# A change to a kernel

A Trainium2 kernel in raw Bass. Each change is traced through the code before it is run; then its result is given, and at the end why.

## The inputs

From the reference program:

~~~python
kernel_name = 'mk_conv_seq_d1_conv_nchw256_3f3193'
_drawn_inputs = setup_inputs
def setup_inputs(seed: int = 0):
    np.random.seed(seed)
    _w = jnp.asarray
    def _rec_inputs():
        import jax
        import jax.numpy as jnp
        _gk = jax.random.key(seed)
        x = -0.0002023 + 1 * jax.random.normal(jax.random.fold_in(_gk, 1), (32, 256, 28, 28), jnp.float32)
        return x
    x = _rec_inputs()
    def _L0_conv_setup():
        import jax, jax.numpy as jnp
        import numpy as np
        KH = KW = 9
        PAD = KH // 2
        NUM_LEVELS = 2
        ANG_LEVELS = 6
        FACBASE = 2
        NBINS = NUM_LEVELS * ANG_LEVELS
        BH, BW = (4, 3)
        EPS = 1e-05
        DN = ('NCHW', 'OIHW', 'NCHW')
        def _logpolar_masks():
            masks = np.zeros((NBINS, 1, KH, KW), np.float32)
            cy, cx = (KH // 2, KW // 2)
            two_pi = 2.0 * np.pi
            for i in range(KH):
                for j in range(KW):
                    dy, dx = (i - cy, j - cx)
                    r = np.hypot(dy, dx)
                    if r < 1.0:
                        continue
                    lev = int(np.floor(np.log(r) / np.log(FACBASE)))
                    lev = min(max(lev, 0), NUM_LEVELS - 1)
                    th = np.arctan2(dy, dx) % two_pi
                    ang = min(int(th / (two_pi / ANG_LEVELS)), ANG_LEVELS - 1)
                    masks[lev * ANG_LEVELS + ang, 0, i, j] = 1.0
            cnt = masks.sum(axis=(1, 2, 3), keepdims=True)
            return masks / np.maximum(cnt, 1.0)
        _MASKS = _logpolar_masks()
        def log_pooling(x):
            B, C, H, W = x.shape
            k = jnp.asarray(_MASKS, dtype=x.dtype)
            y = jax.lax.conv_general_dilated(x.reshape(B * C, 1, H, W), k, (1, 1), [(PAD, PAD), (PAD, PAD)], dimension_numbers=DN)
            y = y.reshape(B, C, BH, BW, H, W)
            y = y.transpose(0, 1, 4, 2, 5, 3)
            return y.reshape(B, C, BH * H, BW * W)
        key = jax.random.key(seed)
        ks = jax.random.split(key, 4)
        B, C, H, W = (32, 256, 28, 28)
        return {'x': jax.random.normal(ks[0], (B, C, H, W), jnp.float32), 'w_conv1': jax.random.normal(ks[1], (C, C, BH, BW), jnp.float32) * 0.02, 'w_center': jax.random.normal(ks[2], (C, C, 1, 1), jnp.float32) * 0.05, 'b_center': jax.random.normal(ks[3], (C,), jnp.float32) * 0.01, 'gamma': jnp.ones((C,), jnp.float32), 'beta': jnp.zeros((C,), jnp.float32)}
    _L0_conv_all = _L0_conv_setup()
    _L0_conv_in = {k: v for k, v in _L0_conv_all.items() if k in ('w_conv1', 'w_center', 'b_center', 'gamma', 'beta', )}
    del _L0_conv_all
    return {
        "x": x,
        "L0_conv_w_conv1": _L0_conv_in["w_conv1"],
        "L0_conv_w_center": _L0_conv_in["w_center"],
        "L0_conv_b_center": _L0_conv_in["b_center"],
        "L0_conv_gamma": _L0_conv_in["gamma"],
        "L0_conv_beta": _L0_conv_in["beta"],
    }
def setup_inputs(seed=0):
    import zlib
    import numpy as np
    out = dict(_drawn_inputs(seed))
    spreads = {'L0_conv_gamma': (1.0, 0.2), 'L0_conv_beta': (0.0, 0.1)}
    factors = {}
    for name, (base, spread) in spreads.items():
        noise = np.random.default_rng([zlib.crc32(name.encode()), seed]).standard_normal(out[name].shape)
        drawn = base * np.exp(spread * noise) if base else spread * noise
        out[name] = jnp.asarray(drawn.astype(out[name].dtype))
    for name, factor in factors.items():
        out[name] = (out[name] * factor).astype(out[name].dtype)
    return out
~~~

## The kernel

This version passes the check below.

~~~python
from contextlib import ExitStack
import concourse.bass as bass
import numpy as np
from concourse import mybir
def conv_bn_relu_program(nc, x, w_bins, w_center, b_center, gamma, beta, out, y_dram):
    F32 = mybir.dt.float32
    F32R = mybir.dt.float32r
    ALU = mybir.AluOpType
    ACT = mybir.ActivationFunctionType
    AXIS_X = mybir.AxisListType.X
    IMAGES, CHANNELS, H, W = x.shape
    P = 128
    CH = CHANNELS // P
    HW = H * W
    U = W // 2
    HALF = U * H
    EPS = 1e-5
    PAIRS = IMAGES // 2
    CENTER, BELOW, BELOW_LEFT, ABOVE, ABOVE_RIGHT, PAIR_BELOW, PAIR_ABOVE, RIGHT, LEFT, FIRST_POOLED = range(10)
    PLANES = [((0, H), (2, W)),
              ((0, H), (0, W - 2)),
              ((0, H), (0, W - 2)),
              ((0, H), (2, W)),
              ((0, H - 2), (0, W)),
              ((2, H), (0, W))]
    POOLED = len(PLANES)
    PLANE = H * (W - 2)
    TAPS = FIRST_POOLED + POOLED
    GROUPS = [(0, 3, 1.0, 0), (3, 5, -1.0, 0), (5, 7, 1.0, 0),
              (7, 9, 1.0 / 2, 1), (9, 11, 1.0 / 14, 2), (11, 15, 1.0 / 11, 3)]
    GROUP_OF_POOLED = {0: 4, 2: 5}
    LOADS = [(1, 0, 4), (7, 4, 2), (9, 6, 2), (11, 8, 4)]
    SPLIT_SLOTS = 6
    SUM_SLOTS = 4
    RING, LATE, LATEST = 2, 2, 3
    TAIL = 1 + RING + LATE + LATEST + LATE
    ROUNDS, REST = divmod(IMAGES, TAIL)
    BANKS = [[0, 2], [4, 0]]
    SHARED = [0, 1]
    COMMON = 6
    x_img = x.rearrange("n (p c) h w -> n p c (h w)", p=P)
    out_img = out.rearrange("n (p c) h w -> n p (c h w)", p=P)
    w_bins_v = w_bins.rearrange("(p c) k o -> p c k o", p=P)
    w_center_v = w_center.rearrange("(p c) o -> p c o", p=P)
    ctx = ExitStack()
    with ctx:
        def sb(name, shape, dt=F32):
            return ctx.enter_context(nc.sbuf_tensor(name, shape, dt))
        def sem(name):
            return ctx.enter_context(nc.semaphore(name))
        with ExitStack() as weights:
            w_hi, w_lo = [], []
            for c in range(CH):
                for kind, split in (("hi", w_hi), ("lo", w_lo)):
                    split.append(weights.enter_context(
                        nc.sbuf_tensor(f"w_{kind}{c}", [P, TAPS, CHANNELS], F32R)))
        late = sb("late", [P, CH * LATE, TAPS * CHANNELS])
        with ExitStack() as pieces:
            pieces_size = [0]
            def piece_of(name, shape):
                pieces_size[0] += -(-int(np.prod(shape[1:])) // 8) * 8
                return pieces.enter_context(nc.sbuf_tensor(name, shape, F32))
            x_pad = piece_of("x_pad", [P, W + 4, H + 2])
            row2 = piece_of("row2", [P, W + 3, H + 8])
            row3 = piece_of("row3", [P, W + 2, H + 3])
            row3v = piece_of("row3v", [P, W + 2, H + 5])
            box3 = piece_of("box3", [P, W + 2, H + 4])
            box4 = piece_of("box4", [P, W + 2, H + 3])
            ends = piece_of("ends", [P, W, H + 4])
            pooled = piece_of("pooled", [P, SUM_SLOTS, PLANE])
        latest = sb("latest", [P, pieces_size[0]])[:, 0:LATEST * 2 * CH * HW]\
            .rearrange("p (d b c f) -> p d b c f", d=LATEST, b=2, c=CH)
        x_stage = sb("x_stage", [P, CH, HW])
        x_hi = sb("x_hi", [P, CH, W, H + 2], F32R)
        x_lo = sb("x_lo", [P, CH, W, H + 2], F32R)
        d_hi = sb("d_hi", [P, W + 1, H + 2], F32R)
        d_lo = sb("d_lo", [P, W + 1, H + 2], F32R)
        v_hi = sb("v_hi", [P, W, H + 1], F32R)
        v_lo = sb("v_lo", [P, W, H + 1], F32R)
        def over_slots(first, rows, cols):
            flat = pooled[:, :, :].rearrange("p a f -> p (a f)")
            return flat[:, first * PLANE:first * PLANE + rows * cols].rearrange("p (w h) -> p w h", h=cols)
        d_sum = [over_slots(2 * c, W + 1, H) for c in range(CH)]
        v_sum = [over_slots(2 - 2 * c, W, H + 1) for c in range(CH)]
        pooled_hi = sb("pooled_hi", [P, SPLIT_SLOTS, PLANE], F32R)
        pooled_lo = sb("pooled_lo", [P, SPLIT_SLOTS, PLANE], F32R)
        common = sb("common", [P, CH, U, H])
        y_stage = sb("y_stage", [P, CH, HW])
        w_stage = sb("w_stage", [P, CH, TAPS, CHANNELS])
        ring = w_stage[:, :, :, :].rearrange("p c k o -> p (c k o)")[:, 0:RING * 2 * CH * HW]\
            .rearrange("p (d b c f) -> p d b c f", d=RING, b=2, c=CH)
        def late_slot(k):
            both = late[:, k, 0:2 * CH * HW].rearrange("p (b c f) -> p b c f", b=2, c=CH)
            return both[:, 0], both[:, 1]
        slots = [(y_stage, x_stage)] + [(ring[:, d, 0], ring[:, d, 1]) for d in range(RING)]\
            + [late_slot(k) for k in range(LATE)] + [(latest[:, k, 0], latest[:, k, 1]) for k in range(LATEST)]\
            + [late_slot(LATE + k) for k in range(LATE)]
        pivot_stats = sb("pivot_stats", [P, CH, 2, 6])
        pivot_moments = sb("pivot_moments", [P, CH, 2])
        minus_pivot = sb("minus_pivot", [P, CH])
        sums = sb("sums", [P, 2, CH, IMAGES])
        totals = sb("totals", [P, 2, CH])
        square = sb("square", [P, CH])
        mean = sb("mean", [P, CH])
        bias = sb("bias", [P, CH])
        gam = sb("gam", [P, CH])
        bet = sb("bet", [P, CH])
        var = sb("var", [P, CH])
        std = sb("std", [P, CH])
        rstd = sb("rstd", [P, CH])
        newton = sb("newton", [P, CH])
        bn_scale = sb("bn_scale", [P, CH])
        bn_shift = sb("bn_shift", [P, CH])
        acc = ctx.enter_context(nc.psum_tensor("acc", [P, 8, 512], F32))
        params_loaded = sem("params_loaded")
        w_loaded = [[sem(f"w_loaded{c}{g}") for g in range(len(LOADS))] for c in range(CH)]
        w_pairs_ready = sem("w_pairs_ready")
        w_hi_ready = sem("w_hi_ready")
        w_lo_ready = sem("w_lo_ready")
        borders_zeroed = sem("borders_zeroed")
        x_loaded = [sem(f"x_loaded{c}") for c in range(CH)]
        x_pad_ready = sem("x_pad_ready")
        x_hi_ready = sem("x_hi_ready")
        x_lo_ready = sem("x_lo_ready")
        d_sum_ready = sem("d_sum_ready")
        d_hi_ready = sem("d_hi_ready")
        d_lo_ready = sem("d_lo_ready")
        windows_done = sem("windows_done")
        v_sum_ready = sem("v_sum_ready")
        v_hi_ready = sem("v_hi_ready")
        v_lo_ready = sem("v_lo_ready")
        row2_ready = sem("row2_ready")
        row3_ready = sem("row3_ready")
        row3v_ready = sem("row3v_ready")
        box3_ready = sem("box3_ready")
        box4_ready = sem("box4_ready")
        ends_ready = sem("ends_ready")
        pooled_ready = sem("pooled_ready")
        pooled_hi_ready = sem("pooled_hi_ready")
        pooled_lo_ready = sem("pooled_lo_ready")
        pooled_done = sem("pooled_done")
        common_copied = sem("common_copied")
        banks_taken = sem("banks_taken")
        pivot_ready = sem("pivot_ready")
        y_measured = sem("y_measured")
        y_saved = sem("y_saved")
        bn_chain = sem("bn_chain")
        var_ready = sem("var_ready")
        std_ready = sem("std_ready")
        bn_ready = sem("bn_ready")
        tail_loaded = [sem(f"tail_loaded{d}") for d in range(TAIL)]
        scaled = sem("scaled")
        relu_done = sem("relu_done")
        stored = [sem(f"stored{d}") for d in range(TAIL)]
        BORDERS = 18
        KINDS = 2
        MOMENTS = KINDS * CH
        BANKS_FREE = 3
        COMMON_FREE = 1
        def wait_from_one(engine, semaphore, count):
            if isinstance(count, int) and count <= 0:
                return
            engine.wait_ge(semaphore, count)
        def plane_size(m):
            (h0, h1), (w0, w1) = PLANES[m]
            return (h1 - h0) * (w1 - w0)
        def tail_image(round_, d):
            return TAIL * round_ + d - 1
        block = ctx.enter_context(nc.Block())
        @block.gpsimd
        def _(pool):
            n = 0
            for edge in (std[:, :], x_pad[:, 0:2, :], x_pad[:, W + 2:W + 4, :], x_pad[:, 2:W + 2, 0:H + 2:H + 1],
                         x_hi[:, 0, :, 0:H + 2:H + 1], x_lo[:, 0, :, 0:H + 2:H + 1],
                         x_hi[:, 1, :, 0:H + 2:H + 1], x_lo[:, 1, :, 0:H + 2:H + 1],
                         d_hi[:, :, 0:H + 2:H + 1], d_lo[:, :, 0:H + 2:H + 1],
                         row2[:, :, :],
                         row3[:, :, 0:1], row3[:, :, H + 1:H + 3],
                         row3v[:, :, 0:2], row3v[:, :, H + 3:H + 5],
                         box3[:, :, 0:H + 4:H + 3],
                         ends[:, :, 0:2], ends[:, :, H + 2:H + 4]):
                if edge.dtype == F32R:
                    edge = edge.bitcast(F32)
                nc.gpsimd.memset(edge, 0.0).then_inc(borders_zeroed, 1)
                n += 1
            assert n == BORDERS
        @block.sync
        def _(sp):
            def load_set(image, c):
                sp.dma_start(x_stage[:, c],
                             x_img[bass.ds(image, 1), :, c].rearrange("n p f -> p (n f)"))\
                    .then_inc(x_loaded[c], 16)
            def load_weights(c):
                sp.dma_start(w_stage[:, c, CENTER, :], w_center_v[:, c, :]).then_inc(w_loaded[c][0], 16)
                for g, (tap, first, count) in enumerate(LOADS):
                    sp.dma_start(w_stage[:, c, tap:tap + count, :], w_bins_v[:, c, first:first + count, :])\
                        .then_inc(w_loaded[c][g], 16)
            def image_steps(image, first=False, last=False):
                if not last:
                    for c in range(CH):
                        sp.wait_ge(x_lo_ready, 2 * image + c + 1)
                        load_set(image + 1, c)
                if not first:
                    sp.wait_ge(banks_taken, 2 * image + BANKS_FREE)
                    sp.dma_start(y_dram[bass.ds(image - 1, 1)].rearrange("n p f -> p (n f)"),
                                 y_stage[:, :, :].rearrange("p c f -> p (c f)")).then_inc(y_saved, 16)
            def tail_load(round_, d):
                y_slot, x_slot = slots[d]
                image = tail_image(round_, d)
                sp.dma_start(y_slot[:, :, :].rearrange("p c f -> p (c f)"),
                             y_dram[bass.ds(image, 1)].rearrange("n p f -> p (n f)"))\
                    .then_inc(tail_loaded[d], 16)
                sp.dma_start(x_slot[:, :, :].rearrange("p c f -> p (c f)"),
                             x_img[bass.ds(image, 1)].rearrange("n p c f -> p (n c f)"))\
                    .then_inc(tail_loaded[d], 16)
            def reload(round_, d):
                sp.wait_ge(stored[d], 16 * round_)
                tail_load(round_, d)
            load_set(0, 0)
            load_weights(0)
            load_set(0, 1)
            load_weights(1)
            for dst, src in ((bias, b_center), (gam, gamma), (bet, beta)):
                sp.dma_start(dst[:, :], src).then_inc(params_loaded, 16)
            image_steps(0, first=True)
            with sp.Fori(1, IMAGES - 1) as image:
                image_steps(image)
            sp.wait_ge(y_saved, 16 * TAIL)
            sp.wait_ge(w_lo_ready, CH * len(GROUPS))
            for d in range(1, 1 + RING):
                tail_load(0, d)
            image_steps(IMAGES - 1, last=True)
            sp.wait_ge(pooled_done, POOLED * (2 * IMAGES - 1))
            for d in range(1 + RING, 1 + RING + LATE):
                tail_load(0, d)
            sp.wait_ge(pooled_lo_ready, 2 * POOLED * IMAGES)
            for d in range(1 + RING + LATE, TAIL - LATE):
                tail_load(0, d)
            sp.wait_ge(pooled_done, POOLED * 2 * IMAGES)
            for d in range(TAIL - LATE, TAIL):
                tail_load(0, d)
            sp.wait_ge(y_saved, 16 * (IMAGES - 1))
            with sp.Fori(1, ROUNDS) as round_:
                for d in range(TAIL):
                    reload(round_, d)
            for d in range(REST):
                reload(ROUNDS, d)
            for d in range(TAIL):
                sp.wait_ge(stored[d], 16 * (ROUNDS + (d < REST)))
        @block.scalar
        def _(act):
            def split_weights(c, groups):
                for g in groups:
                    a, b, factor, load = GROUPS[g]
                    act.wait_ge(w_loaded[c][load], 32 if load == 0 else 16)
                    if a == PAIR_BELOW:
                        act.wait_ge(w_pairs_ready, c + 1)
                    nc.scalar.activation(w_hi[c][:, a:b, :], w_stage[:, c, a:b, :], ACT.Copy,
                                         scale=factor).then_inc(w_hi_ready, 1)
            def spread_x(s, c, image):
                act.wait_ge(x_loaded[c], 16 * (image + 1))
                x_in = x_stage[:, c].rearrange("p (h w) -> p w h", w=W)
                nc.scalar.activation(x_pad[:, 2:W + 2, 1:H + 1], x_in, ACT.Copy).then_inc(x_pad_ready, 1)
                wait_from_one(act, windows_done, s - 1)
                nc.scalar.activation(x_hi[:, c, :, 1:H + 1], x_in, ACT.Copy).then_inc(x_hi_ready, 1)
            def split_pooled(n, k):
                size = plane_size(k % POOLED)
                wait_from_one(act, pooled_done, n - SPLIT_SLOTS + 1)
                act.wait_ge(pooled_ready, n + 1)
                nc.scalar.activation(pooled_hi[:, k % SPLIT_SLOTS, 0:size], pooled[:, k % SUM_SLOTS, 0:size],
                                     ACT.Copy).then_inc(pooled_hi_ready, 1)
            def measure(image, o):
                act.wait_ge(banks_taken, 2 * (image + 1) + BANKS_FREE)
                act.wait_ge(pivot_ready, 1)
                act.wait_ge(common_copied, image + 1 + COMMON_FREE)
                used_up = common[:, :, :, :].rearrange("p c u h -> p (c u h)")
                for kind, function in enumerate((ACT.Identity, ACT.Square)):
                    wait_from_one(act, y_measured, MOMENTS * image + KINDS * o + kind)
                    nc.scalar.activation(used_up, y_stage[:, o], function, bias=minus_pivot[:, o:o + 1],
                                         accum_out=sums[:, kind, o, bass.ds(image, 1)]).then_inc(y_measured, 1)
            def image_steps(image, first=False, last=False):
                for c in range(CH):
                    s = 2 * image + c
                    n = POOLED * s
                    k = POOLED * c
                    wait_from_one(act, windows_done, s)
                    act.wait_ge(d_sum_ready, s + 1)
                    nc.scalar.activation(d_hi[:, :, 1:H + 1], d_sum[c], ACT.Copy).then_inc(d_hi_ready, 1)
                    act.wait_ge(v_sum_ready, s + 1)
                    nc.scalar.activation(v_hi[:, :, :], v_sum[c], ACT.Copy).then_inc(v_hi_ready, 1)
                    if c == 1 and not first:
                        measure(image - 1, 1)
                    if first and c == 0:
                        split_weights(0, [3, 4, 5])
                    split_pooled(n, k)
                    split_pooled(n + 1, k + 1)
                    if first and c == 0:
                        split_weights(1, [0, 1, 2])
                    if not (last and c == CH - 1):
                        spread_x(s + 1, 1 - c, image + c)
                    for m in range(2, POOLED - 1):
                        split_pooled(n + m, k + m)
                    if c == CH - 1:
                        act.wait_ge(windows_done, s + 1)
                        wait_from_one(act, y_measured, MOMENTS * image)
                        nc.scalar.activation(common[:, :, :, :].rearrange("p c u h -> p c (u h)"),
                                             acc[:, COMMON:COMMON + CH, 0:HALF], ACT.Copy)\
                            .then_inc(common_copied, 1)
                    if first and c == 0:
                        split_weights(1, [3, 4, 5])
                    split_pooled(n + POOLED - 1, k + POOLED - 1)
                    if c == 0 and not first:
                        measure(image - 1, 0)
            def store(round_, d):
                image = IMAGES - 1 if isinstance(round_, int) and round_ == d == 0 else tail_image(round_, d)
                act.dma_start(out_img[bass.ds(image, 1)].rearrange("n p f -> p (n f)"),
                              slots[d][1][:, :, :].rearrange("p c f -> p (c f)")).then_inc(stored[d], 16)
            def tail_round(round_, count):
                for d in range(count):
                    turn = round_ * TAIL + d
                    x_slot = slots[d][1]
                    for o in range(CH):
                        act.wait_ge(scaled, CH * turn + o + 1)
                        nc.scalar.activation(x_slot[:, o], x_slot[:, o], ACT.Relu,
                                             bias=bn_shift[:, o:o + 1]).then_inc(relu_done, 1)
                    act.wait_ge(relu_done, CH * (turn + 1))
                    store(round_, d)
            act.sem_inc(common_copied, COMMON_FREE)
            act.wait_ge(borders_zeroed, 1)
            nc.scalar.activation(std[:, :], std[:, :], ACT.Sqrt)
            act.wait_ge(borders_zeroed, BORDERS)
            spread_x(0, 0, 0)
            split_weights(0, [0, 1, 2])
            image_steps(0, first=True)
            with act.Fori(1, IMAGES - 1) as image:
                image_steps(image)
            image_steps(IMAGES - 1, last=True)
            for o in range(CH):
                measure(IMAGES - 1, o)
            act.wait_ge(var_ready, 1)
            nc.scalar.activation(std[:, :], var[:, :], ACT.Sqrt).then_inc(std_ready, 1)
            act.wait_ge(bn_ready, 1)
            tail_round(0, TAIL)
            with act.Fori(1, ROUNDS) as round_:
                tail_round(round_, TAIL)
            tail_round(ROUNDS, REST)
        @block.vector
        def _(dve):
            add = lambda out_, a, b: nc.vector.tensor_tensor(out_, a, b, ALU.add)
            sub = lambda out_, a, b: nc.vector.tensor_tensor(out_, a, b, ALU.subtract)
            chain = [0]
            def link(ins):
                chain[0] += 1
                ins.then_inc(bn_chain, 1)
                dve.wait_ge(bn_chain, chain[0])
            def pair_weights(c):
                dve.wait_ge(w_loaded[c][0], 32)
                add(w_stage[:, c, PAIR_BELOW:PAIR_ABOVE + 1, :], w_stage[:, c, BELOW:ABOVE_RIGHT + 1:2, :],
                    w_stage[:, c, BELOW + 1:ABOVE_RIGHT + 1:2, :]).then_inc(w_pairs_ready, 1)
            def split_weights(c, groups):
                for g in groups:
                    a, b, factor, _ = GROUPS[g]
                    dve.wait_ge(w_hi_ready, c * len(GROUPS) + g + 1)
                    nc.vector.scalar_tensor_tensor(
                        out=w_lo[c][:, a:b, :].rearrange("p k o -> p (k o)"),
                        in0=w_stage[:, c, a:b, :].rearrange("p k o -> p (k o)"), scalar=factor,
                        in1=w_hi[c][:, a:b, :].bitcast(F32).rearrange("p k o -> p (k o)"),
                        op0=ALU.mult, op1=ALU.subtract).then_inc(w_lo_ready, 1)
            def piece(source, left, top, m, dw, dh):
                (h0, h1), (w0, w1) = PLANES[m]
                return source[:, w0 + dw - left:w1 + dw - left, h0 + dh - top:h1 + dh - top]
            def box3_at(m, dw, dh):
                return piece(box3, -1, -2, m, dw, dh)
            def box4_at(m, dw, dh):
                return piece(box4, -1, -3, m, dw, dh)
            def row2_at(m, dw, dh):
                return piece(row2, -2, -4, m, dw, dh)
            def ends_at(m, dh):
                return piece(ends, 0, -2, m, 0, dh)
            def lo_of_pooled(n, k):
                size = plane_size(k % POOLED)
                dve.wait_ge(pooled_hi_ready, n + 1)
                sub(pooled_lo[:, k % SPLIT_SLOTS, 0:size], pooled[:, k % SUM_SLOTS, 0:size],
                    pooled_hi[:, k % SPLIT_SLOTS, 0:size].bitcast(F32)).then_inc(pooled_lo_ready, 1)
            def take_banks(image, parity):
                dve.wait_ge(pooled_done, 2 * POOLED * (image + 1))
                dve.wait_ge(common_copied, image + 1 + COMMON_FREE)
                wait_from_one(dve, y_saved, 16 * image)
                wait_from_one(dve, y_measured, MOMENTS * image)
                for o in (SHARED[parity], 1 - SHARED[parity]):
                    bank = BANKS[parity][o]
                    y_out = y_stage[:, o].rearrange("p (u q h) -> p q u h", q=2, h=H)
                    terms = common[:, o].rearrange("p (q u) h -> p q u h", q=1).to_broadcast([P, 2, U, H])
                    add(y_out, acc[:, bank:bank + 2, 0:HALF].rearrange("p q (u h) -> p q u h", h=H),
                        terms).then_inc(banks_taken, 1)
            def make_pivot():
                dve.wait_ge(banks_taken, 2 + BANKS_FREE)
                for o in range(CH):
                    for half in range(2):
                        link(nc.vector.bn_stats(pivot_stats[:, o, half, :],
                                                y_stage[:, o, half * HALF:(half + 1) * HALF]))
                for o in range(CH):
                    link(nc.vector.bn_aggr(pivot_moments[:, o, :],
                                           pivot_stats[:, o].rearrange("p a b -> p (a b)")))
                nc.vector.tensor_scalar(minus_pivot[:, :], pivot_moments[:, :, 0], -1.0, None, ALU.mult)\
                    .then_inc(pivot_ready, 1)
            def image_steps(image, parity, first=False, second=False):
                for c in range(CH):
                    s = 2 * image + c
                    n = POOLED * s
                    k = POOLED * c
                    def pooled_sum(m, a, b):
                        wait_from_one(dve, pooled_lo_ready, n + m - SUM_SLOTS + 1)
                        if m == 0:
                            dve.wait_ge(d_lo_ready, s + 1)
                        if m == 2:
                            dve.wait_ge(v_lo_ready, s + 1)
                        (_, _), (w0, w1) = PLANES[m]
                        slot = pooled[:, (k + m) % SUM_SLOTS, 0:plane_size(m)]
                        add(slot.rearrange("p (w h) -> p w h", w=w1 - w0), a, b).then_inc(pooled_ready, 1)
                    dve.wait_ge(x_hi_ready, s + 1)
                    sub(x_lo[:, c, :, 1:H + 1], x_stage[:, c].rearrange("p (h w) -> p w h", w=W),
                        x_hi[:, c, :, 1:H + 1].bitcast(F32)).then_inc(x_lo_ready, 1)
                    if first and c == 0:
                        pair_weights(0)
                        split_weights(0, [0, 1, 2])
                    wait_from_one(dve, pooled_ready, n)
                    dve.wait_ge(x_pad_ready, s + 1)
                    add(row2[:, 1:2 + W, 4:4 + H], x_pad[:, 1:2 + W, 1:1 + H],
                        x_pad[:, 2:3 + W, 1:1 + H]).then_inc(row2_ready, 1)
                    wait_from_one(dve, pooled_lo_ready, n - 2)
                    sub(d_sum[c][:, 0:W + 1:2, :], x_pad[:, 1:2 + W:2, 1:1 + H], x_pad[:, 2:3 + W:2, 1:1 + H])
                    sub(d_sum[c][:, 1:W:2, :], x_pad[:, 3:3 + W:2, 1:1 + H], x_pad[:, 2:2 + W:2, 1:1 + H])\
                        .then_inc(d_sum_ready, 1)
                    wait_from_one(dve, pooled_lo_ready, n)
                    add(v_sum[c], x_pad[:, 2:2 + W, 0:H + 1], x_pad[:, 2:2 + W, 1:H + 2])\
                        .then_inc(v_sum_ready, 1)
                    dve.wait_ge(row2_ready, s + 1)
                    add(row3[:, :, 1:1 + H], row2[:, 0:2 + W, 4:4 + H], x_pad[:, 2:4 + W, 1:1 + H])\
                        .then_inc(row3_ready, 1)
                    dve.wait_ge(d_hi_ready, s + 1)
                    sub(d_lo[:, :, 1:H + 1], d_sum[c], d_hi[:, :, 1:H + 1].bitcast(F32))\
                        .then_inc(d_lo_ready, 1)
                    if first and c == 0:
                        split_weights(0, [3])
                    add(ends[:, :, 2:2 + H], x_pad[:, 0:W, 1:1 + H], x_pad[:, 4:4 + W, 1:1 + H])\
                        .then_inc(ends_ready, 1)
                    dve.wait_ge(row3_ready, s + 1)
                    add(row3v[:, :, 2:3 + H], row3[:, :, 0:1 + H], row3[:, :, 1:2 + H])\
                        .then_inc(row3v_ready, 1)
                    dve.wait_ge(v_hi_ready, s + 1)
                    sub(v_lo[:, :, :], v_sum[c], v_hi[:, :, :].bitcast(F32)).then_inc(v_lo_ready, 1)
                    if first and c == 0:
                        split_weights(0, [4, 5])
                        pair_weights(1)
                    if c == 0 and not first:
                        take_banks(image - 1, 1 - parity)
                    dve.wait_ge(row3v_ready, s + 1)
                    add(box4[:, :, :], row3v[:, :, 0:3 + H], row3v[:, :, 2:5 + H]).then_inc(box4_ready, 1)
                    add(box3[:, :, 1:3 + H], row3v[:, :, 1:3 + H], row3[:, :, 1:3 + H])\
                        .then_inc(box3_ready, 1)
                    dve.wait_ge(box4_ready, s + 1)
                    pooled_sum(0, box4_at(0, -3, -3), row2_at(0, -4, -4))
                    pooled_sum(1, box4_at(1, 3, 0), row2_at(1, 3, 4))
                    dve.wait_ge(box3_ready, s + 1)
                    pooled_sum(2, box3_at(2, 3, -2), row2_at(2, 3, -4))
                    lo_of_pooled(n, k)
                    pooled_sum(3, box3_at(3, -3, 2), row2_at(3, -4, 4))
                    lo_of_pooled(n + 1, k + 1)
                    dve.wait_ge(ends_ready, s + 1)
                    pooled_sum(4, box3_at(4, 0, 3), ends_at(4, 4))
                    lo_of_pooled(n + 2, k + 2)
                    pooled_sum(5, box3_at(5, 0, -3), ends_at(5, -4))
                    for m in range(3, POOLED):
                        lo_of_pooled(n + m, k + m)
                    if first and c == 0:
                        split_weights(1, range(len(GROUPS)))
                    if second and c == 0:
                        make_pivot()
            dve.sem_inc(banks_taken, BANKS_FREE)
            dve.wait_ge(borders_zeroed, BORDERS)
            image_steps(0, 0, first=True)
            image_steps(1, 1, second=True)
            with dve.Fori(1, PAIRS) as pair:
                image_steps(2 * pair, 0)
                image_steps(2 * pair + 1, 1)
            take_banks(IMAGES - 1, 1)
            dve.wait_ge(y_measured, MOMENTS * IMAGES)
            link(nc.vector.reduce_sum(totals[:, :, :], sums[:, :, :, :], AXIS_X))
            link(nc.vector.tensor_scalar(totals[:, :, :], totals[:, :, :], 1.0 / (IMAGES * HW), None, ALU.mult))
            link(nc.vector.tensor_tensor(square[:, :], totals[:, 0, :], totals[:, 0, :], ALU.mult))
            link(sub(var[:, :], totals[:, 1, :], square[:, :]))
            nc.vector.tensor_scalar(var[:, :], var[:, :], 0.0, EPS, ALU.max, ALU.add).then_inc(var_ready, 1)
            dve.wait_ge(params_loaded, 48)
            dve.wait_ge(pivot_ready, 1)
            link(sub(mean[:, :], totals[:, 0, :], minus_pivot[:, :]))
            link(add(mean[:, :], mean[:, :], bias[:, :]))
            link(sub(bn_shift[:, :], bias[:, :], mean[:, :]))
            dve.wait_ge(std_ready, 1)
            link(nc.vector.reciprocal(rstd[:, :], std[:, :]))
            link(nc.vector.tensor_tensor(newton[:, :], rstd[:, :], rstd[:, :], ALU.mult))
            link(nc.vector.tensor_tensor(newton[:, :], newton[:, :], var[:, :], ALU.mult))
            link(nc.vector.tensor_scalar(newton[:, :], newton[:, :], -0.5, 1.5, ALU.mult, ALU.add))
            link(nc.vector.tensor_tensor(rstd[:, :], rstd[:, :], newton[:, :], ALU.mult))
            link(nc.vector.tensor_tensor(bn_scale[:, :], rstd[:, :], gam[:, :], ALU.mult))
            link(nc.vector.tensor_tensor(bn_shift[:, :], bn_shift[:, :], bn_scale[:, :], ALU.mult))
            add(bn_shift[:, :], bn_shift[:, :], bet[:, :]).then_inc(bn_ready, 1)
            def scale_image(d):
                y_slot, x_slot = slots[d]
                for o in range(CH):
                    x_t = x_slot[:, o].rearrange("p (h w) -> p w h", w=W)
                    nc.vector.scalar_tensor_tensor(
                        out=x_t, in0=y_slot[:, o].rearrange("p (w h) -> p w h", h=H),
                        scalar=bn_scale[:, o:o + 1], in1=x_t, op0=ALU.mult, op1=ALU.add).then_inc(scaled, 1)
            def scale_loaded(round_, d):
                dve.wait_ge(tail_loaded[d], 32 * round_ if d == 0 else 32 * round_ + 32)
                scale_image(d)
            scale_image(0)
            for d in range(1, TAIL):
                scale_loaded(0, d)
            with dve.Fori(1, ROUNDS) as round_:
                for d in range(TAIL):
                    scale_loaded(round_, d)
            for d in range(REST):
                scale_loaded(ROUNDS, d)
        @block.tensor
        def _(pe):
            def products(c, o, tap, bank, hi, lo, us, hs, w0, h0, start=False, stop=False):
                outs = slice(o * P, (o + 1) * P)
                place = acc[:, bank, 0:HALF].rearrange("p (u h) -> p u h", h=H)[:, us[0]:us[1], hs[0]:hs[1]]
                hi_in, lo_in = (a[:, w0:w0 + 2 * (us[1] - us[0]) - 1:2, h0:h0 + hs[1] - hs[0]]
                                for a in (hi, lo))
                nc.tensor.matmul(place, w_hi[c][:, tap, outs], hi_in, start=start, stop=False)
                nc.tensor.matmul(place, w_lo[c][:, tap, outs], hi_in, start=False, stop=False)
                return nc.tensor.matmul(place, w_hi[c][:, tap, outs], lo_in, start=False, stop=stop)
            ALL_U, ALL_H = (0, U), (0, H)
            with pe.Fori(0, PAIRS) as pair:
                for parity in range(2):
                    image = 2 * pair + parity
                    for c in range(CH):
                        s = 2 * image + c
                        start = c == 0
                        def weights_split(g):
                            pe.wait_ge(w_lo_ready, c * len(GROUPS) + g + 1)
                        weights_split(0)
                        pe.wait_ge(x_lo_ready, s + 1)
                        xs = (x_hi[:, c], x_lo[:, c])
                        if c == 0:
                            pe.wait_ge(banks_taken, 2 * image - 2 + BANKS_FREE)
                            pe.wait_ge(common_copied, image + COMMON_FREE)
                        for o in (1 - SHARED[parity], SHARED[parity]):
                            even = BANKS[parity][o]
                            odd = even + 1
                            shared = o == SHARED[parity]
                            if c == 0 and shared:
                                pe.wait_ge(banks_taken, 2 * image - 1 + BANKS_FREE)
                            products(c, o, CENTER, even, *xs, ALL_U, ALL_H, 0, 1, start=start)
                            products(c, o, CENTER, odd, *xs, ALL_U, ALL_H, 1, 1, start=start)
                            if not shared:
                                weights_split(2)
                            products(c, o, PAIR_BELOW, COMMON + o, *xs, ALL_U, ALL_H, 0, 2, start=start)
                            products(c, o, PAIR_ABOVE, COMMON + o, *xs, ALL_U, ALL_H, 1, 0, stop=not start)
                            if not shared:
                                pe.wait_ge(d_lo_ready, s + 1)
                            products(c, o, BELOW_LEFT, even, d_hi, d_lo, ALL_U, ALL_H, 0, 2)
                            products(c, o, BELOW, odd, d_hi, d_lo, ALL_U, ALL_H, 1, 2)
                            products(c, o, ABOVE, even, d_hi, d_lo, ALL_U, ALL_H, 1, 0)
                            products(c, o, ABOVE_RIGHT, odd, d_hi, d_lo, ALL_U, ALL_H, 2, 0)
                            if not shared:
                                weights_split(3)
                                pe.wait_ge(v_lo_ready, s + 1)
                            products(c, o, RIGHT, even, v_hi, v_lo, ALL_U, ALL_H, 1, 1)
                            products(c, o, RIGHT, odd, v_hi, v_lo, (0, U - 1), ALL_H, 2, 1)
                            products(c, o, LEFT, even, v_hi, v_lo, (1, U), ALL_H, 1, 0)
                            last = products(c, o, LEFT, odd, v_hi, v_lo, ALL_U, ALL_H, 0, 0)
                        last.then_inc(windows_done, 1)
                        for m, (hs, (w0, w1)) in enumerate(PLANES):
                            if m in GROUP_OF_POOLED:
                                weights_split(GROUP_OF_POOLED[m])
                            slot = (POOLED * c + m) % SPLIT_SLOTS
                            hi, lo = (a[:, slot, 0:plane_size(m)].rearrange("p (w h) -> p w h", w=w1 - w0)
                                      for a in (pooled_hi, pooled_lo))
                            us = (w0 // 2, w1 // 2)
                            pe.wait_ge(pooled_lo_ready, POOLED * s + m + 1)
                            for o in range(CH):
                                for q in range(2):
                                    last = products(c, o, FIRST_POOLED + m, BANKS[parity][o] + q, hi, lo,
                                                    us, hs, q, 0, stop=(c == CH - 1 and m == POOLED - 1))
                            last.then_inc(pooled_done, 1)
def kernel(x, L0_conv_w_conv1, L0_conv_w_center, L0_conv_b_center, L0_conv_gamma, L0_conv_beta):
    import numpy as np
    import concourse.bacc as bacc
    from concourse import mybir
    from concourse.bass_utils import run_bass_kernel_spmd
    images, channels, height, width = x.shape
    order = [1, 2, 4, 5, 0, 3, 9, 6, 11, 8, 7, 10]
    w = np.asarray(L0_conv_w_conv1)
    bins = w.shape[2] * w.shape[3]
    halves = np.arange(channels).reshape(128, -1).T.reshape(-1)
    w_bins = np.ascontiguousarray(
        w.reshape(channels, channels, bins).transpose(1, 2, 0)[:, order][:, :, halves])
    w_center = np.ascontiguousarray(
        np.asarray(L0_conv_w_center).reshape(channels, channels).transpose(1, 0)[:, halves])
    def per_partition(v):
        return np.ascontiguousarray(np.asarray(v).reshape(128, -1))
    arrays = {
        "x": np.ascontiguousarray(x),
        "w_bins": w_bins,
        "w_center": w_center,
        "b_center": per_partition(L0_conv_b_center),
        "gamma": per_partition(L0_conv_gamma),
        "beta": per_partition(L0_conv_beta),
    }
    nc = bacc.Bacc("TRN2", target_bir_lowering=False, num_devices=1)
    f32 = mybir.dt.float32
    args = [nc.dram_tensor(name, a.shape, f32, kind="ExternalInput").ap() for name, a in arrays.items()]
    out = nc.dram_tensor("out", (images, channels, height, width), f32, kind="ExternalOutput").ap()
    y_dram = nc.dram_tensor("y_dram", (images, 128, channels // 128 * height * width), f32,
                            kind="Internal").ap()
    conv_bn_relu_program(nc, *args, out, y_dram)
    result = run_bass_kernel_spmd(nc, [arrays], core_ids=[0])
    return result.results[0]["out"]
~~~

## The check

Each version is built for the chip and then run in the instruction-level simulator with its race detector on. The run must end, and the outputs must be finite and agree with the reference within bounds. A version can fail by a data race, a semaphore race, a deadlock, NaN or inf, wrong values, a read of memory that it has not written, or a refusal by the build. The simulator fills memory that was never written with NaN and refuses most reads of bytes that still belong to an earlier tile.

## Change 1, to the kernel above

~~~diff
--- before.py
+++ after.py
@@ -29,6 +29,7 @@
     GROUPS = [(0, 3, 1.0, 0), (3, 5, -1.0, 0), (5, 7, 1.0, 0),
               (7, 9, 1.0 / 2, 1), (9, 11, 1.0 / 14, 2), (11, 15, 1.0 / 11, 3)]
     GROUP_OF_POOLED = {0: 4, 2: 5}
+    DVE_GROUPS = 3
     LOADS = [(1, 0, 4), (7, 4, 2), (9, 6, 2), (11, 8, 4)]
     SPLIT_SLOTS = 6
     SUM_SLOTS = 4
@@ -116,7 +117,9 @@
         w_loaded = [[sem(f"w_loaded{c}{g}") for g in range(len(LOADS))] for c in range(CH)]
         w_pairs_ready = sem("w_pairs_ready")
         w_hi_ready = sem("w_hi_ready")
+        w_scaled = sem("w_scaled")
         w_lo_ready = sem("w_lo_ready")
+        w_lo_rest_ready = sem("w_lo_rest_ready")
         borders_zeroed = sem("borders_zeroed")
         x_loaded = [sem(f"x_loaded{c}") for c in range(CH)]
         x_pad_ready = sem("x_pad_ready")
@@ -164,6 +167,12 @@
         def plane_size(m):
             (h0, h1), (w0, w1) = PLANES[m]
             return (h1 - h0) * (w1 - w0)
+        def pair_weights(engine, c):
+            engine.wait_ge(w_loaded[c][0], 32)
+            engine.tensor_tensor(w_stage[:, c, PAIR_BELOW:PAIR_ABOVE + 1, :],
+                                 w_stage[:, c, BELOW:ABOVE_RIGHT + 1:2, :],
+                                 w_stage[:, c, BELOW + 1:ABOVE_RIGHT + 1:2, :], ALU.add)\
+                .then_inc(w_pairs_ready, 1)
         def tail_image(round_, d):
             return TAIL * round_ + d - 1
         block = ctx.enter_context(nc.Block())
@@ -184,6 +193,19 @@
                 nc.gpsimd.memset(edge, 0.0).then_inc(borders_zeroed, 1)
                 n += 1
             assert n == BORDERS
+            pair_weights(nc.gpsimd, 1)
+            scalings = 0
+            for c in range(CH):
+                for g in range(DVE_GROUPS if c == 0 else 0, len(GROUPS)):
+                    a, b, factor, _ = GROUPS[g]
+                    pool.wait_ge(w_hi_ready, c * len(GROUPS) + g + 1)
+                    unsplit = w_stage[:, c, a:b, :]
+                    if factor != 1.0:
+                        nc.gpsimd.tensor_scalar(unsplit, unsplit, factor, None, ALU.mult).then_inc(w_scaled, 1)
+                        scalings += 1
+                        pool.wait_ge(w_scaled, scalings)
+                    nc.gpsimd.tensor_tensor(w_lo[c][:, a:b, :], unsplit, w_hi[c][:, a:b, :].bitcast(F32),
+                                            ALU.subtract).then_inc(w_lo_rest_ready, 1)
         @block.sync
         def _(sp):
             def load_set(image, c):
@@ -226,7 +248,8 @@
             with sp.Fori(1, IMAGES - 1) as image:
                 image_steps(image)
             sp.wait_ge(y_saved, 16 * TAIL)
-            sp.wait_ge(w_lo_ready, CH * len(GROUPS))
+            sp.wait_ge(w_lo_ready, DVE_GROUPS)
+            sp.wait_ge(w_lo_rest_ready, CH * len(GROUPS) - DVE_GROUPS)
             for d in range(1, 1 + RING):
                 tail_load(0, d)
             image_steps(IMAGES - 1, last=True)
@@ -292,10 +315,9 @@
                         measure(image - 1, 1)
                     if first and c == 0:
                         split_weights(0, [3, 4, 5])
+                        split_weights(1, range(len(GROUPS)))
                     split_pooled(n, k)
                     split_pooled(n + 1, k + 1)
-                    if first and c == 0:
-                        split_weights(1, [0, 1, 2])
                     if not (last and c == CH - 1):
                         spread_x(s + 1, 1 - c, image + c)
                     for m in range(2, POOLED - 1):
@@ -306,8 +328,6 @@
                         nc.scalar.activation(common[:, :, :, :].rearrange("p c u h -> p c (u h)"),
                                              acc[:, COMMON:COMMON + CH, 0:HALF], ACT.Copy)\
                             .then_inc(common_copied, 1)
-                    if first and c == 0:
-                        split_weights(1, [3, 4, 5])
                     split_pooled(n + POOLED - 1, k + POOLED - 1)
                     if c == 0 and not first:
                         measure(image - 1, 0)
@@ -353,11 +373,7 @@
                 chain[0] += 1
                 ins.then_inc(bn_chain, 1)
                 dve.wait_ge(bn_chain, chain[0])
-            def pair_weights(c):
-                dve.wait_ge(w_loaded[c][0], 32)
-                add(w_stage[:, c, PAIR_BELOW:PAIR_ABOVE + 1, :], w_stage[:, c, BELOW:ABOVE_RIGHT + 1:2, :],
-                    w_stage[:, c, BELOW + 1:ABOVE_RIGHT + 1:2, :]).then_inc(w_pairs_ready, 1)
-            def split_weights(c, groups):
+            def lo_of_weights(c, groups):
                 for g in groups:
                     a, b, factor, _ = GROUPS[g]
                     dve.wait_ge(w_hi_ready, c * len(GROUPS) + g + 1)
@@ -422,8 +438,8 @@
                     sub(x_lo[:, c, :, 1:H + 1], x_stage[:, c].rearrange("p (h w) -> p w h", w=W),
                         x_hi[:, c, :, 1:H + 1].bitcast(F32)).then_inc(x_lo_ready, 1)
                     if first and c == 0:
-                        pair_weights(0)
-                        split_weights(0, [0, 1, 2])
+                        pair_weights(nc.vector, 0)
+                        lo_of_weights(0, range(DVE_GROUPS))
                     wait_from_one(dve, pooled_ready, n)
                     dve.wait_ge(x_pad_ready, s + 1)
                     add(row2[:, 1:2 + W, 4:4 + H], x_pad[:, 1:2 + W, 1:1 + H],
@@ -441,8 +457,6 @@
                     dve.wait_ge(d_hi_ready, s + 1)
                     sub(d_lo[:, :, 1:H + 1], d_sum[c], d_hi[:, :, 1:H + 1].bitcast(F32))\
                         .then_inc(d_lo_ready, 1)
-                    if first and c == 0:
-                        split_weights(0, [3])
                     add(ends[:, :, 2:2 + H], x_pad[:, 0:W, 1:1 + H], x_pad[:, 4:4 + W, 1:1 + H])\
                         .then_inc(ends_ready, 1)
                     dve.wait_ge(row3_ready, s + 1)
@@ -450,9 +464,6 @@
                         .then_inc(row3v_ready, 1)
                     dve.wait_ge(v_hi_ready, s + 1)
                     sub(v_lo[:, :, :], v_sum[c], v_hi[:, :, :].bitcast(F32)).then_inc(v_lo_ready, 1)
-                    if first and c == 0:
-                        split_weights(0, [4, 5])
-                        pair_weights(1)
                     if c == 0 and not first:
                         take_banks(image - 1, 1 - parity)
                     dve.wait_ge(row3v_ready, s + 1)
@@ -473,8 +484,6 @@
                     pooled_sum(5, box3_at(5, 0, -3), ends_at(5, -4))
                     for m in range(3, POOLED):
                         lo_of_pooled(n + m, k + m)
-                    if first and c == 0:
-                        split_weights(1, range(len(GROUPS)))
                     if second and c == 0:
                         make_pivot()
             dve.sem_inc(banks_taken, BANKS_FREE)
@@ -541,7 +550,10 @@
                         s = 2 * image + c
                         start = c == 0
                         def weights_split(g):
-                            pe.wait_ge(w_lo_ready, c * len(GROUPS) + g + 1)
+                            if c == 0 and g < DVE_GROUPS:
+                                pe.wait_ge(w_lo_ready, g + 1)
+                            else:
+                                pe.wait_ge(w_lo_rest_ready, c * len(GROUPS) + g + 1 - DVE_GROUPS)
                         weights_split(0)
                         pe.wait_ge(x_lo_ready, s + 1)
                         xs = (x_hi[:, c], x_lo[:, c])
~~~

### Trace

1. The diff, hunk by hunk.
 - `DVE_GROUPS = 3` is a new constant.
 - Semaphores `w_scaled` and `w_lo_rest_ready` are added.
 - `pair_weights(engine, c)` becomes shared; it waits on `w_loaded[c][0]`, writes `w_stage[:, c, 5:7]`, and increments `w_pairs_ready`.
 - GpSimd, after its 18 memsets, runs `pair_weights(nc.gpsimd, 1)` and then 9 group splits into `w_lo`, some scaling `w_stage` in place first.
 - SP waits for `w_lo_ready` 3 and `w_lo_rest_ready` 9 before the ring loads.
 - ScalarE does all of `split_weights(1, ...)` right after `split_weights(0, [3, 4, 5])`; the two later calls go.
 - VectorE keeps `pair_weights(nc.vector, 0)` and groups 0 to 2 of c=0; its other weight work goes.
 - TensorE's `weights_split` selects one of the two semaphores.

2. Counts on the split semaphores. GpSimd's range is 3..5 for c=0 and 0..5 for c=1, so 3+6 = 9 increments of `w_lo_rest_ready`; SP waits for 12-3 = 9. VectorE gives 3 on `w_lo_ready`. TensorE: c=0, g=0 waits `w_lo_ready` 1; c=0, g=2 waits 3; c=0, g=3 waits rest 0+4-3 = 1; c=0, g=5 would be 3; c=1, g=0 waits 6+1-3 = 4; c=1, g=5 waits 9. GpSimd produces in that same order. Each of these semaphores has one incrementing engine, so the counts name exact instructions.

3. The in-place scaling. Does GpSimd alter `w_stage` before ScalarE has read it? The scaling follows `pool.wait_ge(w_hi_ready, c * len(GROUPS) + g + 1)`, and ScalarE increments `w_hi_ready` on the activation that reads that group. ScalarE's order is c=0 groups 0,1,2 then 3,4,5, then c=1 groups 0 to 5, so the count matches: c=0, g=3 is 4, c=1, g=1 is 8, c=1, g=5 is 12. The subtract then waits on `w_scaled` with the running count, which is only GpSimd's own. Factors other than 1.0 are groups 1, 3, 4, 5; for c=0 that is 3 scalings, for c=1 it is 4, total 7. The value is w·factor minus hi, what VectorE's fused form gave. Closed.

4. Does the c=1 scaling of taps 3 and 4 by -1.0 damage the pair sums? `pair_weights(nc.gpsimd, 1)` reads taps 1 to 4 and stands earlier on the same engine. The scaling at g=1 follows many GpSimd instructions and waits, and each core handles its own 16 partitions in order, as the Trainium skill's GPSIMD page describes. Group 0 holds taps 0 to 2 and is unscaled. Group 2 of c=1 reads taps 5 and 6 behind `w_hi_ready` 9, which ScalarE reaches after its wait on `w_pairs_ready` 2. The pair add is therefore behind that wait provided 2 means both adds have finished.

5. Legality. GpSimd's operands are all SBUF: `w_stage` fp32, `w_hi` bitcast to fp32, `w_lo` written as F32R like VectorE's earlier output. No PSUM operand is involved. The shapes agree, for example [128, 4, 256] for group 5. Nothing refuses itself here.

6. Deadlock. ScalarE's `split_weights(1, range(6))` now comes inside image 0, c=0, before `split_pooled`. It needs `w_loaded[1][...]`, which SP issues without waiting, and `w_pairs_ready` 2. GpSimd's pair add needs only `w_loaded[1][0]` 32; VectorE's needs `x_hi_ready` 1 and `w_loaded[0][0]` 32, both of which arrive without the c=1 weights. VectorE's wait for `d_hi_ready` 1 comes after its three splits, and ScalarE gives `w_hi_ready` 1 to 3 before waiting for `d_sum_ready`. GpSimd's chain follows ScalarE's. No cycle.

7. The pair semaphore. ScalarE has:
 `if a == PAIR_BELOW: act.wait_ge(w_pairs_ready, c + 1)`
 For c=0, group 2 (taps 5 to 7) waits for 1; for c=1 it waits for 2. Formerly VectorE issued both increments in its own order, c=0 first, so value 1 meant the c=0 pair. Now the increments come from two engines: VectorE's add for c=0 and GpSimd's add for c=1. Is the GpSimd one ordered after the VectorE one, or after ScalarE's first wait?

8. What stands before GpSimd's add: 18 memsets and `engine.wait_ge(w_loaded[1][0], 32)`. Nothing in that chain waits for VectorE or for `w_pairs_ready` or `w_hi_ready`; the first `w_hi_ready` wait comes after the add. The c=1 DMAs are issued after the c=0 ones on SP, but the Trainium skill's DMA page says completion is not FIFO per issuing engine. VectorE's add also waits for `borders_zeroed` 18, `x_hi_ready` 1 and its own `x_lo` subtract, so it can be late on its own account. So both increments are unordered.

9. The consequence. If GpSimd's add completes first, `w_pairs_ready` goes 0 to 1 by c=1, ScalarE's wait for 1 passes, and it reads `w_stage[:, 0, 5:7]`, which VectorE may not have written. On the likely schedule the c=0 loads land first and VectorE increments first, so that data fault need not occur in values. The wait for 1 can nevertheless be met by either of two unordered increments, and that is present on every schedule. No other line on ScalarE orders that read after VectorE's add: `w_loaded[0][0]` covers only the loads.

10. Remaining places. Ring loads over `w_stage` are behind `w_lo_ready` 3 and rest 9, covering the last reads by VectorE and GpSimd; ScalarE's reads lie before those through `w_hi_ready`. `late` over the weights still waits on `pooled_done`. Both close.

11. Weighing. The splits, counts and tail reuse hold. The fault is `w_pairs_ready`, shared by two engines with a wait for 1 that either can satisfy. The unordered read of taps 5 and 6 is its consequence and depends on the schedule; the ambiguous semaphore does not. The forecast is a semaphore race.

Verdict before the run: it fails with a semaphore race (chance of passing: 5 in 100).

### Result

The version failed with a semaphore race.

~~~text
SemaphoreRace: Pool (I-71) increments semaphore 109:w_pairs_ready from 1 to 2 and is not ordered after Activation (I-319)'s wait for it >= 1, which can be met by DVE (I-917) (incremented it to 1) and also by this update: on hardware the wait may pass after either.
~~~

## Trying a fix

Steps 7 and 8 found this: semaphore 109, `w_pairs_ready`, takes Pool's I-71 for c=1 and DVE's I-917 for c=0, and Activation's I-319 wait for 1 cannot tell them apart. A repair must give each `c` its own semaphore, keeping GpSimd's add independent.

~~~diff
--- before.py
+++ after.py
@@ -116,5 +116,5 @@
         params_loaded = sem("params_loaded")
         w_loaded = [[sem(f"w_loaded{c}{g}") for g in range(len(LOADS))] for c in range(CH)]
-        w_pairs_ready = sem("w_pairs_ready")
+        w_pairs_ready = [sem(f"w_pairs_ready{c}") for c in range(CH)]
         w_hi_ready = sem("w_hi_ready")
         w_scaled = sem("w_scaled")
@@ -173,5 +173,5 @@
                                  w_stage[:, c, BELOW:ABOVE_RIGHT + 1:2, :],
                                  w_stage[:, c, BELOW + 1:ABOVE_RIGHT + 1:2, :], ALU.add)\
-                .then_inc(w_pairs_ready, 1)
+                .then_inc(w_pairs_ready[c], 1)
         def tail_image(round_, d):
             return TAIL * round_ + d - 1
@@ -278,5 +278,5 @@
                     act.wait_ge(w_loaded[c][load], 32 if load == 0 else 16)
                     if a == PAIR_BELOW:
-                        act.wait_ge(w_pairs_ready, c + 1)
+                            act.wait_ge(w_pairs_ready[c], 1)
                     nc.scalar.activation(w_hi[c][:, a:b, :], w_stage[:, c, a:b, :], ACT.Copy,
                                          scale=factor).then_inc(w_hi_ready, 1)
~~~

Each pair semaphore now has one increment and one waiter for 1, so ScalarE's read of taps 5 and 6 follows the add of its own `c`. One more semaphore is used. The remaining risk is a fault that the stop hid: GpSimd's scaling of taps 3 and 4 follows its pair add's read of them only by engine order. Later waits on `w_scaled` make that unlikely to matter. Chance of passing: 85 in 100.

The patched version passed the check.

The pass confirms that one semaphore per `c` cures the fault; the patched version was not run on a chip. No wait is added, so GpSimd's add may still finish before VectorE's, and no part of the change is given up. The scaling of taps 3 and 4, named as the remaining risk in the forecast, raised no message: it does not rest on engine order alone, since three waits on `w_scaled`, for the scalings of c=0, stand between the pair add and that scaling. The "must" before the patch is too strict: by the code, a wait for 2 on the one semaphore at both groups would also leave no doubt, but it would hold the c=0 split for GpSimd's add.

## Why change 1 failed

The message gives the rule: a wait for a count must not be open to an increment left unordered. An uncounted increment is safe when ordered after the wait, or after the increments that the wait counted. Before the change VectorE's program order gave the second.

On a chip the values could be wrong (not run): if GpSimd finishes first, ScalarE may read `w_stage[:, 0, 5:7]` before VectorE writes it.

The trace in hindsight. The verdict before the run was right. Steps 7 and 8 decided it, and they hold, but for a slip in step 7: group 2, `(5, 7, 1.0, 0)`, holds taps 5 and 6, not 5 to 7. The recount agrees: 9 increments of `w_lo_rest_ready`, 3 of `w_lo_ready`, 7 scalings, and `w_hi_ready` 9 at c=1 group 2. Step 4's proviso closes from the code: there were only two increments, so count 2 did mean both adds. Step 9's likely order, VectorE first, is the one that the run met. The patched version leaves the splits, scalings and ring waits of steps 2, 3 and 10 as they were.

To carry over. When one of several producers of a counting semaphore, each adding 1, moves to another engine, check every wait below the full count: unless every increment that such a wait does not count is ordered after the wait, or after the increments that it counts, a partial count no longer says whose work is done.
